# A change to a kernel

A Trainium2 kernel in Tile. Each change is traced through the code before it is run; then its result is given, and at the end why.

## The inputs

The reference program's inputs, by name, type and shape:

~~~text
x: float32 [64, 128, 256]
ctx_1024: float32 [64, 128, 256]
L0_xattn_Wq: float32 [256, 16]
L0_xattn_bq: float32 [16]
L0_xattn_Wout: float32 [256, 256]
L0_xattn_bout: float32 [256]
L0_ffn_w_gate: float32 [704, 256]
L0_ffn_w_up: float32 [704, 256]
L0_ffn_w_down: float32 [256, 704]
~~~

## The kernel

This version passes the check below. Parts that the changes do not touch are left out, as marked.

~~~python
from contextlib import ExitStack
import numpy as np
import concourse.bass as bass
import concourse.bacc as bacc
import concourse.tile as tile
from concourse import mybir
from concourse.bass_utils import run_bass_kernel_spmd
from concourse.masks import make_identity
from concourse._compat import with_exitstack
F32 = mybir.dt.float32
F16 = mybir.dt.float16
BF16 = mybir.dt.bfloat16
I32 = mybir.dt.int32
I16 = mybir.dt.int16
U16 = mybir.dt.uint16
AF = mybir.ActivationFunctionType
ALU = mybir.AluOpType
AX = mybir.AxisListType
PSUM = bass.MemoryType.PSUM
P = 128
D = 256
NF = 704
NB = NF // 16
XB = D // 16
EPS = 1e-5
TINY = 1e-12
XS = 1024.0
MAGIC_PAT = 1.5 * 2.0**29
MAGIC_TWO = 1.5 * 2.0**24
NEG = -3.0e38
GAP = {"PE": 0, "V": 127, "A": 143, "G": 100, "SP": 0}
CROSS = 200
LOOK = 120
class Ring:
    def __init__(self, pool, name, shape, dt, bufs):
        self.pool, self.name, self.shape, self.dt, self.bufs = pool, name, shape, dt, bufs
        self.made = []
    def new(self):
        b = Buf(self, len(self.made))
        self.made.append(b)
        return b
class Buf:
    def __init__(self, ring, n):
        self.ring, self.n, self.ops, self.tile = ring, n, [], None
    @property
    def t(self):
        if self.tile is None:
            r = self.ring
            self.tile = r.pool.tile(r.shape, r.dt, tag=r.name, bufs=r.bufs, name=f"{r.name}_{self.n}")
        return self.tile
class Op:
    __slots__ = ("eng", "cost", "fn", "deps", "succ", "dl", "lat", "n", "left", "end", "bufs", "after")
class Order:
    def __init__(self):
        self.ops, self.last_w, self.readers, self.free, self.rings = [], {}, {}, dict.fromkeys(GAP, 0.0), []
    def ring(self, pool, name, shape, dt, bufs=1):
        r = Ring(pool, name, shape, dt, bufs)
        self.rings.append(r)
        return r
    def op(self, eng, cost, fn, r=(), w=(), dl=1e9, lat=0, after=()):
        o = Op()
        o.eng, o.cost, o.fn, o.dl, o.lat, o.n = eng, cost, fn, dl, lat, len(self.ops)
        o.deps, o.succ, o.end, o.bufs, o.after = set(), [], None, set(), set(after)
        for k in r:
            if k in self.last_w:
                o.deps.add(self.last_w[k])
        for k in w:
            if k in self.last_w:
                o.deps.add(self.last_w[k])
            o.deps.update(self.readers.get(k, ()))
        for k in r:
            self.readers.setdefault(k, set()).add(o)
        for k in w:
            self.last_w[k] = o
            self.readers[k] = set()
        for k in (*r, *w):
            b = k[0] if isinstance(k, tuple) else k
            if isinstance(b, Buf) and b not in o.bufs:
                o.bufs.add(b)
                b.ops.append(o)
        o.deps.discard(o)
        self.ops.append(o)
        return o
    def emit(self):
        for ring in self.rings:
            for b in ring.made:
                first = b.ops[0]
                if b.n:
                    first.after.add(ring.made[b.n - 1].ops[0])
                if b.n >= ring.bufs:
                    first.deps.update(ring.made[b.n - ring.bufs].ops)
                first.deps.discard(first)
        self.rings = []
        todo = self.ops
        for o in todo:
            o.left = 0
            for d in o.deps | o.after:
                if d.end is None:
                    d.succ.append(o)
                    o.left += 1
        order, stack, left = [], [o for o in todo if not o.left], {o: o.left for o in todo}
        while stack:
            o = stack.pop()
            order.append(o)
            for s in o.succ:
                left[s] -= 1
                if not left[s]:
                    stack.append(s)
        assert len(order) == len(todo)
        for o in reversed(order):
            for s in o.succ:
                o.dl = min(o.dl, s.dl - self.gap(o, s) - s.cost)
        avail = {e: [] for e in GAP}
        for o in todo:
            if not o.left:
                avail[o.eng].append(o)
        for _ in range(len(todo)):
            best = None
            for e, lst in avail.items():
                if lst:
                    at = min(max(self.free[e], self.ready(o)) for o in lst)
                    if best is None or at < best[0]:
                        best = (at, e)
            at, e = best
            lst = avail[e]
            o = min(
                (o for o in lst if max(self.free[e], self.ready(o)) <= at + LOOK), key=lambda o: (o.dl, o.n)
            )
            lst.remove(o)
            o.end = max(self.free[e], self.ready(o)) + o.cost
            self.free[e] = o.end
            o.fn()
            for s in o.succ:
                s.left -= 1
                if not s.left:
                    avail[s.eng].append(s)
        self.ops = []
    @staticmethod
    def gap(d, o):
        return d.lat + (GAP[o.eng] if d.eng == o.eng and not d.lat else CROSS)
    def ready(self, o):
        return max((d.end + self.gap(d, o) for d in o.deps), default=0.0)
@with_exitstack
def xattn_ffn(ctx: ExitStack, tc: tile.TileContext, x, xt, cx, wq, bq, wo, bo, wgu, wd, out):
    nc = tc.nc
    PE, V, A, G, SP = nc.tensor, nc.vector, nc.scalar, nc.gpsimd, nc.sync
    const = ctx.enter_context(tc.tile_pool(name="const", bufs=1))
    res = ctx.enter_context(tc.tile_pool(name="res", bufs=1))
    S = Order()
    op = S.op
    WgH = res.tile([P, 2, 11, P], F16, name="WgH")
    WgL = res.tile([P, 2, 11, P], F16, name="WgL")
    WdH = res.tile([P, 2, 11, P], F16, name="WdH")
    WdL = res.tile([P, 2, 6, P], F16, name="WdL")
    O = [res.tile([P, D + 1], F32, name=f"O{g}") for g in range(4)]
    MT = res.tile([P, P], F32, name="MT")
    ident = const.tile([P, P], F32, name="ident")
    make_identity(nc, ident)
    ones = const.tile([P, P], F32, name="ones")
    V.memset(ones, 1.0)
    onesm = const.tile([P, P], F32, name="onesm")
    V.memset(onesm, 1.0 / D)
    sel = const.tile([P, 48], F32, name="sel")
    V.memset(sel, 0.0)
    V.memset(sel[:, 16:17], 1.0 / D)
    c_half = const.tile([P, 1], F32, name="c_half")
    V.memset(c_half, 0.5)
    c_mhalf = const.tile([P, 1], F32, name="c_mhalf")
    V.memset(c_mhalf, -0.5)
    c_eps = const.tile([P, 1], F32, name="c_eps")
    V.memset(c_eps, EPS)
    pidx = const.tile([P, 1], I32, name="pidx")
    G.iota(pidx, pattern=[[0, 1]], base=0, channel_multiplier=1)
    bits_i = const.tile([P, 7], I32, name="bits_i")
    bits = const.tile([P, 7], U16, name="bits")
# ... lines 176 to 178 left out
    gscale = const.tile([P, 1], F32, name="gscale")
    dscale = const.tile([P, 1], F32, name="dscale")
    htiny = const.tile([P, 1], F32, name="htiny")
    uh = const.tile([P, 1], F32, name="uh")
    ug = const.tile([P, 1], F32, name="ug")
    ud = const.tile([P, 1], F32, name="ud")
    warm = const.tile([P, 1], F32, name="warm")
    A.activation(warm, c_half, AF.Sqrt)
    Xi = S.ring(res, "Xi", [P, 4, D], F32, 2)
    X = [Xi.new() for _ in range(2)]
    def load_x(q):
        op("SP", 1460, lambda: SP.dma_start(X[q].t, x[:, q]), w=[(X[q], i) for i in range(4)], lat=1900)
    def skew(W, key, **kw):
        for k in range(7):
            s = 64 >> k
            n = P + s - 1
            op(
                "V",
                220,
                lambda k=k, s=s, n=n: V.copy_predicated(
                    W[:, 0:n], bits[:, k : k + 1].broadcast_to([P, n]), W[:, s : s + n]
                ),
                w=[key],
                **kw,
            )
    def snap1(c):
        V.tensor_scalar(c.bitcast(I16), c.bitcast(I16), MAGIC_PAT, MAGIC_PAT, ALU.add, ALU.subtract)
    def snap2(c):
        V.tensor_scalar(c, c, MAGIC_TWO, MAGIC_TWO, ALU.add, ALU.subtract)
    SLOT = 5450.0
    LC = 3
    MARGIN = 2
    LOADS = "x0 wq bq x1 x2 x3 x4 x5 x6 x7 wg x8 x9 x10 x11 wd c0 x12 x13 x14 x15 c1 c2 c3 c4 wo bo c5 c6 c7 X0 X1"
    TO = 66000.0
    TG = 80000.0
    TW = 62000.0
    def x_rings(pool, tag, n, bufs, many):
        def xr(name, shape, dt, nb=None):
            return S.ring(pool, f"{name}{tag}", shape, dt, min(nb or bufs, many))
        return {
            "neg": xr("neg", [P, n], F32),
            "ssq": xr("ssq", [P, n], F32),
            "cc": xr("cc", [P, n, D], F32, 3),
            "junk": xr("junk", [P, D], BF16, 1),
            "am": xr("am", [P, n, XB], F32),
            "y": xr("y", [P, n], F32),
            "t": xr("tt", [P, n], F32),
            "rz": xr("rz", [P, n, XB], F32),
            "shb": xr("shb", [P, n, XB], BF16),
            "s16": xr("s16", [P, 2, n, XB], F16),
            "z": xr("z", [P, n, D], F32),
            "k": xr("k", [P, n, D], I16),
            "c": xr("c", [P, n, D], BF16),
            "xhl": xr("xhl", [P, n, 2, D], F16),
            "xT": xr("xT", [P, n, 4, P], F16, 4),
        }
    xT_of = {}
    def x_stage(R, q, i0, nt, fast, due):
        g, hq = q % 4, q // 4
        T = {k: r.new() for k, r in R.items()}
        Xq = X[q]
        tiles = range(nt)
        sh = [P, nt, XB]
        def sub(k):
            return T[k].t[:, 0:nt]
        def add(lo, hi):
            def f():
                v = Xq.t[:, i0 + lo : i0 + hi]
                e = V if fast else G
                e.tensor_tensor(v, v, O[g][:, 0:D].unsqueeze(1).broadcast_to([P, hi - lo, D]), ALU.add)
            n = hi - lo
            op(
                "V" if fast else "G",
                (60 + 270 * n) if fast else 576 * n,
                f,
                r=[("O", g)],
                w=[(Xq, i0 + i) for i in range(lo, hi)],
            )
        op(
            "V",
            131,
            lambda: V.tensor_scalar(
                sub("neg"), MT[:, 32 * g + 4 * hq + i0 : 32 * g + 4 * hq + i0 + nt], O[g][:, D : D + 1], -1.0, ALU.add, ALU.mult
            ),
            r=[("O", g), "MT"],
            w=[T["neg"]],
        )
        step = 1 if nt == 1 else 2
        for lo in range(0, nt, step):
            add(lo, lo + step)
        for i in tiles:
            op(
                "A",
                400,
                lambda i=i: A.activation(
                    T["cc"].t[:, i], Xq.t[:, i0 + i], AF.Identity, bias=T["neg"].t[:, i : i + 1]
                ),
                r=[(Xq, i0 + i), T["neg"]],
                w=[(T["cc"], i)],
            )
        for i in tiles:
            op(
                "A",
                400,
                lambda i=i: A.activation(
                    T["junk"].t, T["cc"].t[:, i], AF.Square, accum_out=T["ssq"].t[:, i : i + 1]
                ),
                r=[(T["cc"], i)],
                w=[T["ssq"], T["junk"]],
            )
        ccs = [(T["cc"], i) for i in tiles]
        op(
            "V",
            60 + 270 * nt,
            lambda: V.tensor_reduce(
                sub("am"),
                sub("cc").rearrange("p t (j b) -> p t b j", b=XB),
                AX.X,
                ALU.max,
                apply_absolute_value=True,
            ),
            r=ccs,
            w=[T["am"]],
        )
        ssq, y, t = (lambda: sub("ssq")), (lambda: sub("y")), (lambda: sub("t"))
        if fast:
            op(
                "A",
                300,
                lambda: A.activation(t(), ssq(), AF.Sqrt, bias=c_eps, scale=1.0 / D),
                r=[T["ssq"], "tbl"],
                w=[T["t"]],
            )
            op("V", 75, lambda: V.reciprocal(y(), t()), r=[T["t"]], w=[T["y"]])
            op("V", 72, lambda: V.tensor_scalar(t(), t(), TINY / 4.0, None, ALU.mult), w=[T["t"]])
        else:
            op("V", 72, lambda: V.tensor_scalar(ssq(), ssq(), 1.0 / D, EPS, ALU.mult, ALU.add), w=[T["ssq"]])
            op(
                "V",
# ... lines 318 to 322 left out
            op(
                "V",
                72,
                lambda: V.tensor_scalar(
                    y().bitcast(I32), y().bitcast(I32), -1.0, float(0x5F3759DF), ALU.mult, ALU.add
                ),
                w=[T["y"]],
            )
            for _ in range(3):
# ... lines 332 to 338 left out
                op("V", 73, lambda: V.tensor_tensor(t(), t(), ssq(), ALU.mult), r=[T["ssq"]], w=[T["t"]])
                op(
                    "V",
                    73,
                    lambda: V.scalar_tensor_tensor(y(), t(), 1.5, y(), ALU.add, ALU.mult),
                    r=[T["t"]],
                    w=[T["y"]],
# ... lines 346 to 353 left out
        op(
            "V",
            120,
            lambda: V.scalar_tensor_tensor(
                sub("am"), sub("am"), 1.0 / 24.0, t().unsqueeze(2).broadcast_to(sh), ALU.mult, ALU.max
            ),
            r=[T["t"]],
            w=[T["am"]],
        )
        op("V", 60 + 102 * nt, lambda: V.reciprocal(sub("rz"), sub("am")), r=[T["am"]], w=[T["rz"]])
        op(
            "V",
            130,
            lambda: V.scalar_tensor_tensor(
                sub("am"), sub("am"), XS, y().unsqueeze(2).broadcast_to(sh), ALU.mult, ALU.mult
            ),
            r=[T["y"]],
            w=[T["am"]],
        )
        def s16(e):
            return T["s16"].t[:, e, 0:nt]
        op("A", 147, lambda: A.copy(sub("shb"), sub("am")), r=[T["am"]], w=[T["shb"]])
        op("A", 147, lambda: A.copy(s16(0), sub("shb")), r=[T["shb"]], w=[(T["s16"], 0)])
        op(
            "V",
            130,
            lambda: V.tensor_tensor(s16(1), sub("am"), s16(0), ALU.subtract),
            r=[T["am"], (T["s16"], 0)],
            w=[(T["s16"], 1)],
        )
        for i in tiles:
            def zf(i=i):
                (V if fast else G).tensor_tensor(
                    T["z"].t[:, i].rearrange("p (j b) -> p j b", b=XB),
                    T["cc"].t[:, i].rearrange("p (j b) -> p j b", b=XB),
                    T["rz"].t[:, i].unsqueeze(1).broadcast_to([P, 16, XB]),
                    ALU.mult,
                )
            op("V" if fast else "G", 330 if fast else 687, zf, r=[(T["cc"], i), T["rz"]], w=[(T["z"], i)])
        n = nt * D
        op(
            "A",
            190 + 0.83 * n,
            lambda: A.activation(sub("k"), sub("z"), AF.Identity, bias=c_half),
            r=[(T["z"], i) for i in tiles],
            w=[T["k"]],
        )
        op(
            "A",
            190 + 0.83 * n,
            lambda: A.activation(sub("c"), sub("k"), AF.Identity, bias=c_mhalf),
            r=[T["k"]],
            w=[T["c"]],
        )
        op("V", 70 + 0.26 * n, lambda: snap1(sub("c")), w=[T["c"]])
        op("V", 70 + 0.26 * n, lambda: snap2(sub("c")), w=[T["c"]])
        for e in range(2):
            op(
                "V",
                70 + 0.52 * n,
                lambda e=e: V.tensor_tensor(
                    T["xhl"].t[:, 0:nt, e].rearrange("p t (j b) -> p t j b", b=XB),
                    sub("c").rearrange("p t (j b) -> p t j b", b=XB),
                    s16(e).unsqueeze(2).broadcast_to([P, nt, 16, XB]),
                    ALU.mult,
                ),
                r=[T["c"], (T["s16"], e)],
                w=[(T["xhl"], e)],
            )
        op(
            "SP",
            450 * nt,
            lambda: SP.dma_start_transpose(
                sub("xT").rearrange("p t k n -> p (t k) n"), sub("xhl").rearrange("p t e n -> p (t e n)")
            ),
            r=[(T["xhl"], 0), (T["xhl"], 1)],
            w=[T["xT"]],
            lat=1900,
            dl=due - 2000,
        )
        for i in tiles:
            xT_of[4 * q + i0 + i] = (T["xT"], i)
    R1 = x_rings(res, "i", 1, 2, 2)
    ctx.enter_context(tc.manual_schedule())
    with ExitStack() as ph1:
        rp = ph1.enter_context(tc.tile_pool(name="rp", bufs=1))
        wp = ph1.enter_context(tc.tile_pool(name="wp", bufs=1))
        pp = ph1.enter_context(tc.tile_pool(name="pp", bufs=1, space=PSUM))
        Wg = wp.tile([P, 11, D], F32, name="Wg")
        Wdn = wp.tile([P, 2, NF], F32, name="Wdn")
        Wq = wp.tile([P, 2, 32], F32, name="Wq")
        Bq = wp.tile([P, 1], F32, name="Bq")
        Wo = wp.tile([P, 2, D + 1], F32, name="Wo")
        Bo = wp.tile([P, D + 1], F32, name="Bo")
        pss = pp.tile([P, 512], F32, name="pss")[:, 0:P]
        pmn = pp.tile([P, 512], F32, name="pmn")[:, 0:P]
        pg = pp.tile([P, 512], F32, name="pg")[:, 0:P]
        r_m = S.ring(pp, "pm", [P, 512], F32, 2)
        r_q = S.ring(pp, "pq", [P, 512], F32, 1)
        r_c = S.ring(pp, "pk", [P, 512], F32, 1)
        r_v = S.ring(pp, "pv", [P, 512], F32, 1)
        r_xt = S.ring(rp, "xt", [P, 2, 512], F32, 8)
        r_s = S.ring(rp, "s", [P, 512], F32, 6)
        r_sq = S.ring(rp, "xsq", [P, 2, 512], F32, 5)
# ... lines 458 to 475 left out
        prev, at = (), 0.0
        for n in LOADS.split():
            cost, w, f = loads[n]
            prev = (op("SP", cost, f, w=w, lat=1900, dl=at, after=prev),)
            at += cost
        qT = wp.tile([P, 16, 16, 8], F32, name="qT")
        kT = wp.tile([P, 16, P], F32, name="kT")
        Vn = wp.tile([P, 4, 16, 16], F32, name="Vn")
        def qv(hq):
            return qT[:, 4 * hq : 4 * hq + 4].rearrange("p h b r -> p (h b r)")
        xss, xsqs = {}, {}
        for i in range(16):
# ... lines 488 to 490 left out
            m = r_m.new()
            op("G", 1225, lambda b=b, s=s: G.tensor_tensor(s.t, b.t[:, 0], b.t[:, 1], ALU.add), r=[b], w=[s])
            op("PE", 860, lambda s=s, m=m: PE.matmul(m.t, onesm, s.t, start=True, stop=True), r=[s], w=[m])
            op(
                "V",
                1135,
                lambda b=b, m=m: V.tensor_tensor(
                    b.t, b.t, m.t.unsqueeze(1).broadcast_to([P, 2, 512]), ALU.subtract
                ),
                r=[m],
                w=[b],
            )
            op("A", 950, lambda b=b, u=u: A.activation(u.t, b.t, AF.Square), r=[b], w=[u])
            op("G", 1225, lambda u=u: G.tensor_tensor(u.t[:, 0], u.t[:, 0], u.t[:, 1], ALU.add), w=[u])
            if i % 4 == 3:
                hq = i // 4
                qs = [4 * hq + g for g in range(4)]
                def tiled(dst, lhs, src, first, last):
                    for g in range(4):
                        PE.matmul(
                            dst[32 * g : 32 * g + 32],
                            lhs,
                            src(g),
                            start=first,
                            stop=last,
                            tile_position=(0, 32 * g),
                            skip_group_check=True,
                        )
                def row(k):
                    return sel[:, 16 - k : 48 - k]
                def f_mean(hq=hq):
                    for h in range(4):
                        k = 4 * hq + h
                        tiled(pmn, row(k), lambda g: xss[4 * hq + g].t[:, h * P : (h + 1) * P], k == 0, k == 15)
                def f_q(hq=hq, pq=None):
                    for kt in range(2):
                        tiled(pq.t, Wq[:, kt], lambda g: xts[4 * hq + g].t[:, kt], kt == 0, kt == 1)
                def f_ss(hq=hq):
                    for h in range(4):
                        k = 4 * hq + h
                        tiled(pss, row(k), lambda g: xsqs[4 * hq + g].t[:, 0, h * P : (h + 1) * P], k == 0, k == 15)
# ... lines 532 to 536 left out
        rstd = wp.tile([P, P], F32, name="rstd")
        mrow = wp.tile([P, P], F32, name="mrow")
        op("A", 250, lambda: A.activation(rstd, pss, AF.Sqrt, bias=c_eps), r=["pss"], w=["rstd", "tbl"])
        op("A", 1300, lambda: A.activation(warm, c_half, AF.Exp), w=["tbl"], dl=0.0)
        op("V", 880, lambda: V.reciprocal(rstd, rstd), w=["rstd"])
        for hq in range(4):
            pR = r_m.new()
            def f_R(hq=hq, pR=pR):
                for h in range(4):
                    for g in range(4):
                        k = 32 * g + 4 * hq + h
                        PE.matmul(
                            pR.t[32 * g : 32 * g + 32, h * P : (h + 1) * P],
                            ident[:, k : k + 1].broadcast_to([P, 32]),
                            rstd,
                            start=True,
                            stop=True,
                            tile_position=(0, 32 * g),
                            skip_group_check=True,
                        )
            op("PE", 1180, f_R, r=["rstd"], w=[pR])
# ... lines 558 to 564 left out
            op(
                "A",
                640,
                lambda hq=hq: A.activation(qv(hq), qv(hq), AF.Identity, bias=Bq),
                r=["Bq"],
                w=[("qT", hq)],
# ... lines 571 to 575 left out
        sg = wp.tile([P, 11, XB], F32, name="sg")
        rg = wp.tile([P, 11, XB], F32, name="rg")
        sd = wp.tile([P, 2, NB], F32, name="sd")
        rd = wp.tile([P, 2, NB], F32, name="rd")
        st3 = wp.tile([P, 3], F32, name="st3")
        sq = wp.tile([P, 11, XB], F32, name="sq")
        rown = wp.tile([P, 11], F32, name="rown")
        dg = wp.tile([P, 3, P], F32, name="dg")
        gm = wp.tile([P, 3], F32, name="gm")
        p2 = wp.tile([P, 3], F32, name="p2")
        ip2 = wp.tile([P, 3], F32, name="ip2")
        HgN = wp.tile([P, 2, 11, P], F16, tag="HN", name="HgN")
        LgN = wp.tile([P, 2, 11, P], F16, tag="LN", name="LgN")
        gch = ((0, 4), (4, 8), (8, 11))
        def amax_op(n, dst, src, nb, r, w):
            op(
                "V",
                100 + 1.05 * n,
                lambda: V.tensor_reduce(
                    dst, src.rearrange("p r (j b) -> p r b j", b=nb), AX.X, ALU.max, apply_absolute_value=True
                ),
                r=r,
                w=w,
            )
        for n, (a0, a1) in enumerate(gch):
            amax_op((a1 - a0) * D, sg[:, a0:a1], Wg[:, a0:a1], XB, [("Wg", n)], ["sg"])
        amax_op(1408, sd, Wdn, NB, ["Wd"], ["sd"])
        op("V", 160, lambda: V.tensor_scalar(sg, sg, 1.0 / 24.0, TINY / 4.0, ALU.mult, ALU.max), w=["sg"])
        op("V", 1150, lambda: V.reciprocal(rg, sg), r=["sg"], w=["rg"])
        op("V", 110, lambda: V.tensor_scalar(sd, sd, 1.0 / 24.0, TINY / 4.0, ALU.mult, ALU.max), w=["sd"])
        op("V", 600, lambda: V.reciprocal(rd, sd), r=["sd"], w=["rd"])
        op("V", 240, lambda: V.tensor_reduce(st3[:, 0:1], sg.rearrange("p r b -> p (r b)"), AX.X, ALU.max), r=["sg"], w=["st3"])
        op("V", 150, lambda: V.tensor_reduce(st3[:, 1:2], sd.rearrange("p r b -> p (r b)"), AX.X, ALU.max), r=["sd"], w=["st3"])
        op("V", 240, lambda: V.tensor_tensor(sq, sg, sg, ALU.mult), r=["sg"], w=["sq"])
        op("V", 240, lambda: V.tensor_reduce(rown, sq, AX.X, ALU.add), r=["sq"], w=["rown"])
        op("V", 70, lambda: V.tensor_reduce(st3[:, 2:3], rown, AX.X, ALU.max), r=["rown"], w=["st3"])
        for k in range(3):
            op("V", 130, lambda k=k: V.tensor_scalar(dg[:, k], ident, st3[:, k : k + 1], None, ALU.mult), r=["st3"], w=["dg"])
        pm_w = r_v.new()
        op(
            "PE",
            860,
            lambda: PE.matmul(pm_w.t[:, 0 : 3 * P], ones, dg.rearrange("p k n -> p (k n)"), start=True, stop=True),
            r=["dg"],
            w=[pm_w],
# ... lines 621 to 628 left out
        def ts(dst, src, s1, s2, o0, o1=None):
            if o1 is None:
                return lambda: V.tensor_scalar(dst, src, s1, None, o0)
            return lambda: V.tensor_scalar(dst, src, s1, s2, o0, o1)
        op("V", 70, ts(gm[:, 2:3], gm[:, 2:3], 1024.0 * 576.0 * 16.0, None, ALU.mult), w=["gm"])
# ... lines 634 to 666 left out
            def c():
                return kb.t[:, 0:n].bitcast(BF16)
# ... lines 669 to 681 left out
        def g_view(t, a0, a1):
            return t[:, :, a0:a1, :].rearrange("p h c n -> p c h n")
        for n, (a0, a1) in enumerate(gch):
            sub = Wg[:, a0:a1]
            w4 = sub.rearrange("p c (h n) -> p c h n", n=P)
            m = (a1 - a0) * D
            quant(sub, sg[:, a0:a1], rg[:, a0:a1], XB, ("Wg", n), "sg", "rg")
            op(
                "A",
# ... lines 691 to 704 left out
        def tr(dst, src):
            return lambda: SP.dma_start_transpose(dst.rearrange("p h c n -> p (h c) n"), src())
        op("SP", 2464, tr(WgH, lambda: HgN.rearrange("p h c n -> p (h c n)")), r=["HN"], w=["WgH"], dl=TW, lat=1900)
        op("SP", 2464, tr(WgL, lambda: LgN.rearrange("p h c n -> p (h c n)")), r=["LN"], w=["WgL"], dl=TW, lat=1900)
        quant(Wdn, sd, rd, NB, "Wd", "sd", "rd")
        Hd = {}
        def d_hi():
            Hd["h"] = wp.tile([P, 2, 2 * NF], F16, tag="HN", name="HdN")
            A.copy(Hd["h"][:, :, 0:NF], Wdn)
        def d_lo():
            Hd["l"] = wp.tile([P, 2, 6 * P], F16, tag="LN", name="LdN")
            G.memset(Hd["l"][:, :, NF : 6 * P], 0.0)
            G.tensor_tensor(Hd["l"][:, :, 0:NF], Wdn, Hd["h"][:, :, 0:NF], ALU.subtract)
        op("A", 1370, d_hi, r=[("Wd", 0), ("Wd", 1)], w=["HN"])
        op("V", 435, lambda: V.tensor_copy(Hd["h"][:, :, NF : 2 * NF], Hd["h"][:, :, 0:NF]), w=["HN"])
        op("G", 2900, d_lo, r=[("Wd", 0), ("Wd", 1), "HN"], w=["LN"])
        op("SP", 2464, tr(WdH, lambda: Hd["h"].rearrange("p h n -> p (h n)")), r=["HN"], w=["WdH"], dl=TW + 8000, lat=1900)
        op("SP", 1344, tr(WdL, lambda: Hd["l"].rearrange("p h n -> p (h n)")), r=["LN"], w=["WdL"], dl=TW + 8000, lat=1900)
        for j in range(8):
            ct = cts[j]
            pk = r_c.new()
            def f_k(ct=ct, pk=pk):
                for kt in range(2):
                    for g in range(4):
                        PE.matmul(
                            pk.t[32 * g : 32 * g + 32, 0:256],
                            Wq[:, kt],
                            ct.t[:, kt, g],
                            start=(kt == 0),
                            stop=(kt == 1),
                            tile_position=(0, 32 * g),
                            skip_group_check=True,
                        )
            op("PE", 900, f_k, r=[ct, "Wq"], w=[pk])
            op(
                "A",
                360,
                lambda j=j, pk=pk: A.activation(
                    kT[:, 2 * j : 2 * j + 2].rearrange("p b t -> p (b t)"), pk.t[:, 0:256], AF.Identity, bias=Bq
                ),
                r=[pk, "Bq"],
                w=[("kT", j)],
            )
            def f_g(j=j):
                for b in (2 * j, 2 * j + 1):
                    PE.matmul(pg, kT[:, b], qT[:, :, b, :], start=(b == 0), stop=(b == 15))
            last_g = op("PE", 430, f_g, r=[("kT", j)] + [("qT", h) for h in range(4)], w=["pg"])
        for j in range(8):
            pv = r_v.new()
            def f_v(j=j, pv=pv):
                for b in range(2):
                    PE.transpose(pv.t[:, b * P : (b + 1) * P], kT[:, 2 * j + b], ident)
            op("PE", 430, f_v, r=[("kT", j)], w=[pv], after=(last_g,))
            op(
                "A",
# ... lines 760 to 767 left out
        W = wp.tile([P, 2 * P], F32, name="Wcor")
        C2 = wp.tile([P, P], F32, name="C2")
        C3 = wp.tile([P, P], F32, name="C3")
        ma = wp.tile([P, 8], F32, name="ma")
        mb = wp.tile([P, 8], F32, name="mb")
        mc = wp.tile([P, 8], F32, name="mc")
        V.memset(mc, NEG)
        nbias = wp.tile([P, 1], F32, name="nbias")
        E = wp.tile([P, P], F32, name="E")
        es = wp.tile([P, 1], F32, name="es")
        M = wp.tile([P, 2 * P], F32, name="M")
        Wp = wp.tile([P, 2, D + 1], F32, name="Wp")
        op(
            "V",
            331,
            lambda: V.tensor_copy(
                W.rearrange("p (a s) -> p a s", a=2), pg.unsqueeze(1).broadcast_to([P, 2, P])
            ),
            r=["pg"],
# ... lines 787 to 789 left out
        pc = r_v.new()
        op("PE", 430, lambda: PE.matmul(pc.t[:, 0:P], ones, W[:, 0:P], start=True, stop=True), r=["W"], w=[pc])
        C = lambda: pc.t[:, 0:P]
        op("V", 202, lambda: V.max(ma, C()), r=[pc], w=["ma"])
# ... lines 794 to 801 left out
        op(
            "A",
            293,
            lambda: A.activation(E, C(), AF.Exp, bias=nbias, scale=1.0 / 1024.0),
            r=[pc, "nbias", "tbl"],
            w=["E"],
        )
        op("A", 1300, lambda: A.activation(warm, c_half, AF.Sqrt), w=["tbl"], dl=TO)
        op("V", 202, lambda: V.max(mb, C2), r=["C2"], w=["mb"])
        op("V", 71, lambda: V.tensor_copy(mc[:, 0:4], mb[:, 0:4]), r=["mb"], w=["mc"])
        op("V", 202, lambda: V.match_replace(C3, mc, C2, NEG), r=["mc", "C2"], w=["C3"])
        op(
            "V",
            335,
            lambda: V.scalar_tensor_tensor(
                M.rearrange("p (a s) -> p a s", a=2),
                C3.unsqueeze(1).broadcast_to([P, 2, P]),
                NEG,
                E.unsqueeze(1).broadcast_to([P, 2, P]),
                ALU.is_equal,
                ALU.mult,
# ... lines 823 to 828 left out
        op("V", 69, lambda: V.tensor_scalar(es, es, 0.5, None, ALU.mult), w=["es"])
        op("V", 75, lambda: V.reciprocal(es, es), w=["es"])
        wm = wp.tile([P, 3], F32, name="wm")
        op("V", 600, lambda: V.tensor_reduce(wm[:, 0:2], Wo[:, :, 0:D], AX.X, ALU.add), r=["Wo"], w=["wm"])
        op("V", 330, lambda: V.tensor_reduce(wm[:, 2:3], Bo[:, 0:D], AX.X, ALU.add), r=["Bo"], w=["wm"])
        op("V", 70, lambda: V.tensor_scalar(Wo[:, :, D], wm[:, 0:2], 1.0 / D, None, ALU.mult), r=["wm"], w=["Wo"])
        op(
# ... lines 836 to 841 left out
        for k in range(2):
            pr = r_m.new()
            op(
                "PE",
                860,
                lambda k=k, pr=pr: PE.matmul(pr.t[:, 0 : D + 1], M[:, 0:P], Wo[:, k], start=True, stop=True),
                r=["M", "Wo"],
                w=[pr],
            )
            if k == 0:
                f = lambda pr=pr: A.activation(Wp[:, 0], pr.t[:, 0 : D + 1], AF.Copy, scale=es)
            else:
                f = lambda pr=pr: V.tensor_scalar(Wp[:, 1], pr.t[:, 0 : D + 1], es, None, ALU.mult)
            op("AV"[k], 390, f, r=[pr, "es"], w=[("Wp", k)])
        for g in range(4):
            po = (r_m, r_q, r_m, r_c)[g].new()
            Vg = Vn[:, g].rearrange("p b (r e) -> p e (b r)", e=2)
            for e in range(2):
                op(
                    "PE",
                    860,
                    lambda g=g, e=e, po=po, Vg=Vg: PE.matmul(
                        po.t[:, 0 : D + 1], Vg[:, e], Wp[:, e], start=(e == 0), stop=(e == 1)
                    ),
                    r=["Vn", ("Wp", e)],
                    w=[po],
                )
            op(
                "V",
                336,
                lambda g=g, po=po: V.tensor_tensor(O[g], po.t[:, 0 : D + 1], Bo, ALU.add),
                r=[po, "Bo"],
                w=[("O", g)],
                dl=TG if g < 2 else TG + SLOT,
            )
        x_stage(R1, 0, 0, 1, True, TG)
        x_stage(R1, 0, 1, 1, True, TG + SLOT)
        op("A", 1300, lambda: A.activation(warm, c_half, AF.Silu), w=["tbl"], dl=TG)
        S.emit()
    xs = ctx.enter_context(tc.tile_pool(name="xs", bufs=1))
    hs = ctx.enter_context(tc.tile_pool(name="hs", bufs=1))
    pp2 = ctx.enter_context(tc.tile_pool(name="pp2", bufs=1, space=PSUM))
    T0 = xT_of[0][0].ops[-1].end + 2000.0
    WgHf = WgH.rearrange("p h c n -> p h (c n)")
    WgLf = WgL.rearrange("p h c n -> p h (c n)")
    NG = 2 * NF
    chunks = ((0, 512), (512, 1024), (1024, NG))
    def hr(name, shape, dt, bufs=2):
        return S.ring(hs, name, shape, dt, bufs)
    Q = {
        "g": hr("g", [P, NF], F32),
        "h": hr("h", [P, NF], F32),
        "s": hr("hs", [P, NB], F32),
        "r": hr("hr", [P, NB], F32),
        "hz": hr("hz", [P, NF], F32),
        "sb": hr("hsb", [P, NB], BF16),
        "s16": hr("hs16", [P, 2, NB], F16),
        "k": hr("hk", [P, NF], I16),
        "c": hr("hc", [P, NF], BF16),
        "hl": hr("hl", [P, 2, NF], F16),
        "hT": hr("hT", [P, 11, P], F16, 4),
        "ev": hr("ev", [P, D], F32),
        "pg": S.ring(pp2, "gu", [P, 1536], F32, 2),
        "pd": S.ring(pp2, "pd", [P, 512], F32, 2),
    }
    def hv(t):
        return t.rearrange("p (j b) -> p j b", b=NB)
    def tile_ops(t):
        B = {k: r.new() for k, r in Q.items()}
        xT, xi = xT_of[t]
        t0 = T0 + SLOT * t
        for n, (c0, c1) in enumerate(chunks):
            def f(c0=c0, c1=c1):
                src = xT.t[:, xi]
                ops = [(0, WgHf, 0), (1, WgHf, 1), (0, WgLf, 0), (1, WgLf, 1), (2, WgHf, 0), (3, WgHf, 1)]
                for m, (b, w, k) in enumerate(ops):
                    PE.matmul(B["pg"].t[:, c0:c1], src[:, b], w[:, k, c0:c1], start=(m == 0), stop=(m == 5))
            op("PE", 6 * (c1 - c0) * 0.422, f, r=[xT, "WgH", "WgL"], w=[(B["pg"], n)], dl=t0 + 1200 * n)
        op(
            "A",
            731,
            lambda: A.activation(B["g"].t, B["pg"].t[:, 0:NF], AF.Silu, scale=ug),
            r=[(B["pg"], 0), (B["pg"], 1), "tbl"],
            w=[B["g"]],
        )
        op(
            "V",
            863,
            lambda: V.scalar_tensor_tensor(B["h"].t, B["pg"].t[:, NF:NG], uh, B["g"].t, ALU.mult, ALU.mult),
            r=[(B["pg"], 1), (B["pg"], 2), B["g"]],
            w=[B["h"]],
        )
        op(
            "V",
            802,
            lambda: V.tensor_reduce(
                B["s"].t,
                B["h"].t.rearrange("p (j b) -> p b j", b=NB),
                AX.X,
                ALU.max,
                apply_absolute_value=True,
            ),
            r=[B["h"]],
            w=[B["s"]],
        )
        op("V", 152, lambda: V.tensor_scalar(B["s"].t, B["s"].t, 1.0 / 24.0, htiny, ALU.mult, ALU.max), w=[B["s"]])
        op("V", 344, lambda: V.reciprocal(B["r"].t, B["s"].t), r=[B["s"]], w=[B["r"]])
        op(
            "G",
            1629,
            lambda: G.tensor_tensor(
                hv(B["hz"].t), hv(B["h"].t), B["r"].t.unsqueeze(1).broadcast_to([P, 16, NB]), ALU.mult
            ),
            r=[B["h"], B["r"]],
            w=[B["hz"]],
        )
        op("A", 130, lambda: A.copy(B["sb"].t, B["s"].t), r=[B["s"]], w=[B["sb"]])
        op("A", 130, lambda: A.copy(B["s16"].t[:, 0], B["sb"].t), r=[B["sb"]], w=[(B["s16"], 0)])
        op(
            "V",
            115,
            lambda: V.tensor_tensor(B["s16"].t[:, 1], B["s"].t, B["s16"].t[:, 0], ALU.subtract),
            r=[B["s"], (B["s16"], 0)],
            w=[(B["s16"], 1)],
        )
        op("A", 773, lambda: A.activation(B["k"].t, B["hz"].t, AF.Identity, bias=c_half), r=[B["hz"]], w=[B["k"]])
        op("A", 773, lambda: A.activation(B["c"].t, B["k"].t, AF.Identity, bias=c_mhalf), r=[B["k"]], w=[B["c"]])
        op("V", 252, lambda: snap1(B["c"].t), w=[B["c"]])
        op("V", 252, lambda: snap2(B["c"].t), w=[B["c"]])
        op(
            "V",
            802,
            lambda: V.tensor_tensor(
                B["hl"].t.rearrange("p e (j b) -> p e j b", b=NB),
                hv(B["c"].t).unsqueeze(1).broadcast_to([P, 2, 16, NB]),
                B["s16"].t.unsqueeze(2).broadcast_to([P, 2, 16, NB]),
                ALU.mult,
            ),
            r=[B["c"], (B["s16"], 0), (B["s16"], 1)],
            w=[B["hl"]],
        )
        op(
            "SP",
            1232,
            lambda: SP.dma_start_transpose(B["hT"].t, B["hl"].t.rearrange("p e n -> p (e n)")),
            r=[B["hl"]],
            w=[B["hT"]],
            lat=1900,
        )
        def f_d():
            hT = B["hT"].t
            pd = B["pd"].t[:, 0:D]
            for b in range(11):
                PE.matmul(pd, hT[:, b], WdH[:, :, b], start=(b == 0), stop=False)
            for b in range(5):
                PE.matmul(pd, hT[:, b], WdL[:, :, b], start=False, stop=False)
            PE.matmul(pd, hT[0:64, 5], WdL[0:64, :, 5], start=False, stop=True)
        op("PE", 1853, f_d, r=[B["hT"], "WdH", "WdL"], w=[B["pd"]], dl=t0 + SLOT * LC)
        op(
            "A",
            358,
            lambda: A.activation(B["ev"].t, B["pd"].t[:, 0:D], AF.Copy, scale=ud),
            r=[B["pd"]],
            w=[B["ev"]],
        )
        q, i = divmod(t, 4)
        v = lambda: X[q].t[:, i]
        op("G", 576, lambda: G.tensor_tensor(v(), v(), B["ev"].t, ALU.add), r=[B["ev"]], w=[(X[q], i)])
        op("SP", 370, lambda: SP.dma_start(out[:, q, i], v()), r=[(X[q], i)], dl=t0 + SLOT * (LC + 2), lat=1900)
    Xr = S.ring(xs, "X", [P, 4, D], F32, 6)
    X += [Xr.new() for _ in range(14)]
    R4 = x_rings(xs, "", 4, 2, 9)
    x_stage(R4, 0, 2, 2, False, T0 + 2 * SLOT)
    for q in range(1, 16):
        if q > 1:
            load_x(q)
        x_stage(R4, q, 0, 4, False, T0 + SLOT * (4 * q - MARGIN))
    for t in range(64):
        tile_ops(t)
    S.emit()
_PERM_D = np.arange(D).reshape(XB, 16).T.reshape(-1)
_PERM_F = np.arange(NF).reshape(NB, 16).T.reshape(-1)
def kernel(
    x,
    ctx_1024,
    L0_xattn_Wq,
    L0_xattn_bq,
    L0_xattn_Wout,
    L0_xattn_bout,
    L0_ffn_w_gate,
    L0_ffn_w_up,
    L0_ffn_w_down,
):
    f = lambda a: np.asarray(a)
    x, cx, wq, bq = f(x), f(ctx_1024), f(L0_xattn_Wq), f(L0_xattn_bq)
    wo, bo = f(L0_xattn_Wout), f(L0_xattn_bout)
    wg, wu, wd = f(L0_ffn_w_gate), f(L0_ffn_w_up), f(L0_ffn_w_down)
    c = np.ascontiguousarray
    x_l = c(
        x.reshape(4, 16, 4, 4, 8, XB, 16).transpose(1, 4, 2, 0, 3, 6, 5).reshape(P, 16, 4, D)
    )
    xt_l = c(
# ... lines 1044 to 1046 left out
    def padq(w):
        z = np.zeros((P, 2, 32), w.dtype)
        z[:, :, :16] = w.reshape(2, P, 16).transpose(1, 0, 2)
        return z
    wq_l = padq(wq)
    bq_l = np.zeros((4, 32), bq.dtype)
# ... lines 1053 to 1058 left out
    wgu_l = c(wgu.reshape(11, P, D).transpose(1, 0, 2))
    wd_l = c(wd[_PERM_D][:, _PERM_F].reshape(2, P, NF).transpose(1, 0, 2))
    arrs = {
        "x": x_l,
# ... lines 1063 to 1070 left out
    }
    nc = bacc.Bacc("TRN2", target_bir_lowering=False, num_devices=1)
    aps = {
        k: nc.dram_tensor(f"in_{k}_dram", v.shape, mybir.dt.from_np(v.dtype), kind="ExternalInput").ap()
        for k, v in arrs.items()
    }
    y = nc.dram_tensor("out_0_dram", (P, 16, 4, D), F32, kind="ExternalOutput").ap()
# ... lines 1078 to 1080 left out
    o = r.results[0]["out_0_dram"]
    o = o.reshape(16, 8, 4, 4, 4, 16, XB).transpose(3, 0, 2, 4, 1, 6, 5).reshape(64, 128, D)
    return c(o)
~~~

## The check

Each version is built for the chip and then run in the instruction-level simulator with its race detector on. The run must end, and the outputs must be finite and agree with the reference within bounds. A version can fail by a data race, a semaphore race, a deadlock, NaN or inf, wrong values, a read of memory that it has not written, or a refusal by the build. The simulator fills memory that was never written with NaN and refuses most reads of bytes that still belong to an earlier tile. Tile gives a tile its slot at its first write; tiles of one tag take their slots in the order in which the code first writes them, while other ready work may be reordered; a deadlock over slots is found when the kernel is built.

## Change 1, to the kernel above

~~~diff
--- before.py
+++ after.py
@@ -226,14 +226,12 @@
             "rz": xr("rz", [P, n, XB], F32),
             "shb": xr("shb", [P, n, XB], BF16),
             "s16": xr("s16", [P, 2, n, XB], F16),
-            "z": xr("z", [P, n, D], F32),
             "k": xr("k", [P, n, D], I16),
-            "c": xr("c", [P, n, D], BF16),
             "xhl": xr("xhl", [P, n, 2, D], F16),
             "xT": xr("xT", [P, n, 4, P], F16, 4),
         }
     xT_of = {}
-    def x_stage(R, q, i0, nt, fast, due):
+    def x_stage(R, q, i0, nt, fast, due, alu):
         g, hq = q % 4, q // 4
         T = {k: r.new() for k, r in R.items()}
         Xq = X[q]
@@ -241,15 +239,16 @@
         sh = [P, nt, XB]
         def sub(k):
             return T[k].t[:, 0:nt]
+        def cv():
+            return sub("k").bitcast(BF16)
         def add(lo, hi):
             def f():
                 v = Xq.t[:, i0 + lo : i0 + hi]
-                e = V if fast else G
-                e.tensor_tensor(v, v, O[g][:, 0:D].unsqueeze(1).broadcast_to([P, hi - lo, D]), ALU.add)
+                (V if alu == "V" else G).tensor_tensor(v, v, O[g][:, 0:D].unsqueeze(1).broadcast_to([P, hi - lo, D]), ALU.add)
             n = hi - lo
             op(
-                "V" if fast else "G",
-                (60 + 270 * n) if fast else 576 * n,
+                alu,
+                (60 + 270 * n) if alu == "V" else 650 * n if n == 1 else 613 * n,
                 f,
                 r=[("O", g)],
                 w=[(Xq, i0 + i) for i in range(lo, hi)],
@@ -383,41 +382,40 @@
         )
         for i in tiles:
             def zf(i=i):
-                (V if fast else G).tensor_tensor(
-                    T["z"].t[:, i].rearrange("p (j b) -> p j b", b=XB),
+                (V if alu == "V" else G).tensor_tensor(
+                    T["cc"].t[:, i].rearrange("p (j b) -> p j b", b=XB),
                     T["cc"].t[:, i].rearrange("p (j b) -> p j b", b=XB),
                     T["rz"].t[:, i].unsqueeze(1).broadcast_to([P, 16, XB]),
                     ALU.mult,
                 )
-            op("V" if fast else "G", 330 if fast else 687, zf, r=[(T["cc"], i), T["rz"]], w=[(T["z"], i)])
+            op(alu, 330 if alu == "V" else 687, zf, r=[T["rz"]], w=[(T["cc"], i)])
         n = nt * D
         op(
             "A",
             190 + 0.83 * n,
-            lambda: A.activation(sub("k"), sub("z"), AF.Identity, bias=c_half),
-            r=[(T["z"], i) for i in tiles],
+            lambda: A.activation(sub("k"), sub("cc"), AF.Identity, bias=c_half),
+            r=ccs,
             w=[T["k"]],
         )
         op(
             "A",
             190 + 0.83 * n,
-            lambda: A.activation(sub("c"), sub("k"), AF.Identity, bias=c_mhalf),
-            r=[T["k"]],
-            w=[T["c"]],
-        )
-        op("V", 70 + 0.26 * n, lambda: snap1(sub("c")), w=[T["c"]])
-        op("V", 70 + 0.26 * n, lambda: snap2(sub("c")), w=[T["c"]])
+            lambda: A.activation(cv(), sub("k"), AF.Identity, bias=c_mhalf),
+            w=[T["k"]],
+        )
+        op("V", 70 + 0.26 * n, lambda: snap1(cv()), w=[T["k"]])
+        op("V", 70 + 0.26 * n, lambda: snap2(cv()), w=[T["k"]])
         for e in range(2):
             op(
                 "V",
                 70 + 0.52 * n,
                 lambda e=e: V.tensor_tensor(
                     T["xhl"].t[:, 0:nt, e].rearrange("p t (j b) -> p t j b", b=XB),
-                    sub("c").rearrange("p t (j b) -> p t j b", b=XB),
+                    cv().rearrange("p t (j b) -> p t j b", b=XB),
                     s16(e).unsqueeze(2).broadcast_to([P, nt, 16, XB]),
                     ALU.mult,
                 ),
-                r=[T["c"], (T["s16"], e)],
+                r=[T["k"], (T["s16"], e)],
                 w=[(T["xhl"], e)],
             )
         op(
@@ -433,7 +431,7 @@
         )
         for i in tiles:
             xT_of[4 * q + i0 + i] = (T["xT"], i)
-    R1 = x_rings(res, "i", 1, 2, 2)
+    R1 = x_rings(res, "i", 1, 4, 4)
     ctx.enter_context(tc.manual_schedule())
     with ExitStack() as ph1:
         rp = ph1.enter_context(tc.tile_pool(name="rp", bufs=1))
@@ -874,8 +872,8 @@
                 w=[("O", g)],
                 dl=TG if g < 2 else TG + SLOT,
             )
-        x_stage(R1, 0, 0, 1, True, TG)
-        x_stage(R1, 0, 1, 1, True, TG + SLOT)
+        for i in range(4):
+            x_stage(R1, 0, i, 1, True, TG + i * SLOT, "VVGG"[i])
         op("A", 1300, lambda: A.activation(warm, c_half, AF.Silu), w=["tbl"], dl=TG)
         S.emit()
     xs = ctx.enter_context(tc.tile_pool(name="xs", bufs=1))
@@ -890,10 +888,9 @@
         return S.ring(hs, name, shape, dt, bufs)
     Q = {
         "g": hr("g", [P, NF], F32),
-        "h": hr("h", [P, NF], F32),
+        "h": hr("h", [P, NF], F32, 3),
         "s": hr("hs", [P, NB], F32),
         "r": hr("hr", [P, NB], F32),
-        "hz": hr("hz", [P, NF], F32),
         "sb": hr("hsb", [P, NB], BF16),
         "s16": hr("hs16", [P, 2, NB], F16),
         "k": hr("hk", [P, NF], I16),
@@ -950,10 +947,10 @@
             "G",
             1629,
             lambda: G.tensor_tensor(
-                hv(B["hz"].t), hv(B["h"].t), B["r"].t.unsqueeze(1).broadcast_to([P, 16, NB]), ALU.mult
+                hv(B["h"].t), hv(B["h"].t), B["r"].t.unsqueeze(1).broadcast_to([P, 16, NB]), ALU.mult
             ),
-            r=[B["h"], B["r"]],
-            w=[B["hz"]],
+            r=[B["r"]],
+            w=[B["h"]],
         )
         op("A", 130, lambda: A.copy(B["sb"].t, B["s"].t), r=[B["s"]], w=[B["sb"]])
         op("A", 130, lambda: A.copy(B["s16"].t[:, 0], B["sb"].t), r=[B["sb"]], w=[(B["s16"], 0)])
@@ -964,7 +961,7 @@
             r=[B["s"], (B["s16"], 0)],
             w=[(B["s16"], 1)],
         )
-        op("A", 773, lambda: A.activation(B["k"].t, B["hz"].t, AF.Identity, bias=c_half), r=[B["hz"]], w=[B["k"]])
+        op("A", 773, lambda: A.activation(B["k"].t, B["h"].t, AF.Identity, bias=c_half), r=[B["h"]], w=[B["k"]])
         op("A", 773, lambda: A.activation(B["c"].t, B["k"].t, AF.Identity, bias=c_mhalf), r=[B["k"]], w=[B["c"]])
         op("V", 252, lambda: snap1(B["c"].t), w=[B["c"]])
         op("V", 252, lambda: snap2(B["c"].t), w=[B["c"]])
@@ -1011,11 +1008,10 @@
     Xr = S.ring(xs, "X", [P, 4, D], F32, 6)
     X += [Xr.new() for _ in range(14)]
     R4 = x_rings(xs, "", 4, 2, 9)
-    x_stage(R4, 0, 2, 2, False, T0 + 2 * SLOT)
     for q in range(1, 16):
         if q > 1:
             load_x(q)
-        x_stage(R4, q, 0, 4, False, T0 + SLOT * (4 * q - MARGIN))
+        x_stage(R4, q, 0, 4, False, T0 + SLOT * (4 * q - MARGIN), "G")
     for t in range(64):
         tile_ops(t)
     S.emit()
~~~

### Trace

1. Hunks in order.
- `x_rings`: rings `z` and `c` are dropped.
- `x_stage` gains `alu` and `cv()`, a BF16 view of the I16 tile `k`. The engine of `add` follows `alu`.
- `zf` writes `cc` in place. The I16 rounding reads `cc`. The second activation, `snap1`, `snap2` and the `xhl` products use `cv()`.
- `R1 = x_rings(res, "i", 1, 4, 4)`: more slots per tag in `res`.
- Phase 1 runs four `x_stage` calls on `R1`, with `"VVGG"[i]` and `fast` True.
- `Q`: `h` gets 3 slots and `hz` is dropped. GpSimd scales `h` in place, and the rounding reads `h`.
- The call `x_stage(R4, 0, 2, 2, ...)` is removed, and the q loop passes `"G"`.
No PSUM ring and no hand-written semaphore changes.

2. In-place `zf`. Do earlier readers of `cc` see the scaled data? `op` does `o.deps.update(self.readers.get(k, ()))` for each written key. The Square op reads `(T["cc"], i)` and the `am` reduce reads `ccs`, so with `w=[(T["cc"], i)]` both precede `zf`. The rounding op reads `ccs`, whose last writers are now the `zf` ops, so it is emitted after them and Tile places the waits from the tile accesses. Output and first input have the same rearranged pattern on the same SBUF bytes, which GpSimd may access. No later op needs the unscaled `cc`: `ssq` and `am` are already formed.

3. In-place `A.activation(cv(), sub("k"), ...)`. The read of `T["k"]` left the `r` list, but `w=[T["k"]]` still takes `self.last_w[k]`, the rounding op. I16 and BF16 are both 2 bytes, so element j is read and written at the same address, [P, nt, 256] on both sides. The first write of the `k` tile is the I16 rounding, which covers all of `sub("k")`, so `cv()` reads only written bytes. `snap1` bitcasts the BF16 view back to I16, which gives the same bytes. The chain rounding, conversion, `snap1`, `snap2` is linked by `w=[T["k"]]`, and both products carry `r=[T["k"], ...]`. The Trainium skill does not say whether ScalarE may convert dtype in place; element sizes and addresses match exactly, which leaves a small risk of refusal only.

4. Ring counts of `R1`. `min(nb or bufs, many)` gives 4 for most rings, `cc` min(3,4) = 3, `junk` 1, `xT` min(4,4) = 4. Four stages use `cc` buffers n = 0..3. Buffer 3 has `b.n >= ring.bufs`, so its first op depends on all ops of buffer 0: Identity, Square, reduce, `zf`, rounding. None of these depends on stage 3, so there is no cycle. `xT` buffers 0..3 are read only in phase 2; could a phase-1 write wait on them? With 4 slots for 4 buffers none is reused, and the condition `b.n >= ring.bufs` is never met. That line closes the deadlock suspicion.

5. Tiles 2 and 3 moved to phase 1. `xT_of[4*0 + i0 + 0]` gives keys 0, 1, 2, 3, each `(T["xT"], 0)` with shape [P, 1, 4, P]; `src = xT.t[:, xi]` with xi = 0 is in range. The q loop fills keys 4..63 (q = 15: 60..63). `X[0]` has 4 sub-tiles, loaded as `X0` in `LOADS`; `add` for i0 = 3 touches `Xq.t[:, 3:4]` under key `(Xq, 3)`. `MT[:, 3:4]` and `O[0]` are the columns that the removed call read as `MT[:, 2:4]`. `last_w` persists over `emit`, so the phase-2 residual add on `(X[0], i)` still follows. `R4` now makes 15 buffers per ring; `xT` buffer n ≥ 4 waits on tile ops of q − 4, which do not depend on stage q. Removing the first call only shifts n down by one.

6. Activation table key. All four phase-1 stages are `fast` and read `"tbl"` in their Sqrt. The last writer is the `warm` Sqrt. The Silu `warm` op writes `"tbl"` afterwards and so depends on all four readers. GpSimd with `fast` True runs only `add` and `zf`, both SBUF operands. The fast and slow paths both yield `y` as the inverse root and `t` as the floor; the slow tail is left out and is not judged here.

7. In-place `h`. The `s` reduce reads `B["h"]`; the GpSimd op writes `B["h"]` and so depends on that reader, and on `B["r"]`. The rounding reads `B["h"]` after it. For t = 0, 1, 2 the ring hands out fresh slots; t = 3 waits on all ops of t = 0, and t = 63 on those of t = 60. Those ops precede in the dataflow, so no cycle forms. Nothing else named `hz`, `z` or `T["c"]` remains in the printed lines.

8. SBUF, `res` before, bytes per partition. Weights 3 × 5632 + 3072 = 19968; `O` about 4 × 1056 = 4224; `MT` 512; `Xi` 8192. `R1` before: `cc` 2048, `junk` 512, `z` 2048, `k` 1024, `c` 1024, `xhl` 2048, `xT` 2048, small rings about 700: about 11450. `R1` after: `cc` 3072, `junk` 512, `k` 2048, `xhl` 4096, `xT` 4096, small rings 4 × (4×32 + 64 + 64 + 32 + 64) = 1408: about 15230. Growth is about 3.8 KiB, held through phase 1.

9. Does phase 1 still fit? Printed `wp`: `Wg` 11264, `Wdn` 5632, `Wo` 2056, `Bo` 1028, `qT` 8192, `kT` 8192, `Vn` 4096, `HN` 5632, `LN` 5632, `Wp` 2056, `dg` 1536, `W` and `M` 2048, five of 512 (`rstd`, `mrow`, `C2`, `C3`, `E`) 2560, scales about 2800, rest about 700: about 63400. Printed `rp`: `xt` 32768, `s` 12288, `xsq` 20480 = 65536. `const` about 2500; `res` about 48100. Sum about 179500 bytes. The Trainium skill page "SBUF — State Buffer" gives about 208 KiB usable, 212992 bytes, leaving about 33 KB for the rings of `cts` and of `quant`. Those lines are left out, so the total cannot be formed.

10. Phase 2. `xs` loses `z` 2 × 4096 and `c` 2 × 2048 = 12288. `hs` loses `hz` 5632 and gains 2816 for `h`. The net change is about −11 KiB after the `res` growth, so space shrinks there. PSUM rings are untouched in both phases.

11. Weighing. No printed line shows an unordered access, an unwritten read or a slot cycle. The riskiest new access is the in-place I16 to BF16 activation on `k`, closed by `w=[T["k"]]` and equal element sizes; next is the in-place `zf`, closed by the readers rule in `op`. The open items are the phase-1 space total and a possible refusal of the in-place conversion, both leading to H and neither certain. The version is expected to pass.

Verdict before the run: it passes the check (chance of passing: 77 in 100).

### Result

The version deadlocked.

~~~text
DeadlockException: Deadlock detected!
Tile cc_5_1537 (needed by I-1538, InstActivation from kernel.py::272) is waiting for a slot of tag 'cc' of pool 'xs' (bufs=3); all of that tag's slots are held by cc_2_1273, cc_3_1378, cc_4_1473.
Tile gu_8_1644 (needed by I-1645, InstMatmult from kernel.py::915) is waiting for a slot of tag 'gu' of pool 'pp2' (bufs=2); all of that tag's slots are held by gu_6_1542, gu_7_1597.
If the tiles on a line above must be live at the same time, raise bufs= for their tag or give some of them another tag.
  line 1074, in kernel: with tile.TileContext(nc) as tc:
~~~

## Trying a fix

The first line says that `cc_5`, the buffer of q = 6, waits in an Identity activation for one of the 3 `cc` slots, held by `cc_2` to `cc_4`; the second says that a matmul waits for a `gu` slot. In `emit` only `b.ops[0]`, the Identity of i = 0, depends on the ops of buffer n - 3. Those of i = 1 to 3 write other keys, `(T["cc"], i)`, so one can be emitted first, likely before the rounding of `cc_2`. The change made that rounding, on ScalarE too, the last reader of `cc`, in place of `zf`. In ScalarE's order it then stands behind the activation that waits for it, as does the Silu that would free `gu_6`. A repair can hold every op of a buffer behind its first. `emit` is the place, since `gu` and `xhl` have split keys too.

~~~diff
--- before.py
+++ after.py
@@ -91,4 +91,6 @@
                     first.deps.update(ring.made[b.n - ring.bufs].ops)
                 first.deps.discard(first)
+                for o in b.ops[1:]:
+                    o.after.add(first)
         self.rings = []
         todo = self.ops
~~~

Every op of buffer n now follows `b.ops[0]`, which follows all ops of buffer n - bufs, so no printed ring can be touched before its slot's last user is emitted. The edges run forward in creation order, and the printed first ops need nothing from their siblings, so no cycle is expected at the assert. Deadlines move through `succ`, which alters the order in both phases. Slot counts and space stay as they are; a fault hidden behind the deadlock is the main risk. Chance of passing: 86 in 100.

The patched version passed the check.

The run confirms that holding each buffer's later ops behind its first ends the deadlock, and that no second fault showed; the patched version was not run on a chip. It does not show which sibling came early. The last reader of `gu_6` is the VectorE product into `h`, which needs the Silu's result, so the Silu is needed to free `gu_6` but does not free it alone. The patch cures the fault and mends split keys in all rings alike. It gives up emitting a sibling before `b.ops[0]`, also in buffers that reuse no slot, and keeps the whole change.

## Why change 1 failed

Tile assigns a slot at the first write in emitted order, and the ScalarE queue is strict FIFO by the Trainium skill page "PSUM — Partial Sum Buffer". Under `tc.manual_schedule()`, where each engine keeps the order in which its instructions are emitted, a release that stands behind the write waiting for it on one queue never comes.

The passing kernel had the same `emit`. There the rounding read `z`, and `zf` on GpSimd was the last reader of `cc`. That shorter lifetime and the schedule likely protected these lines, not an edge.

On a chip. The build stops while the instructions are being ordered, so no program exists and nothing reaches a chip.

The trace in hindsight. Step 4 tested `cc` only for `R1`: "its first op depends on all ops of buffer 0". With nt = 1 each buffer has one first writer, so that held. But "That line closes the deadlock suspicion" is false beyond `R1`, since the line says nothing of the rings of `R4`. Step 5 took only `xT` from `R4`, and no step visited the `cc` ring there. It was assumed that the first op in program order is also the first emitted.

Step 2 saw the rounding read `ccs` but checked data order only, not that the release of `cc` had moved to ScalarE, the engine that asks for the next slot. Step 11's "No printed line shows an unordered access, an unwritten read or a slot cycle" is false for the cycle.

The byte sums of steps 8 to 10 recount correctly, except that step 8's growth, about 3780 bytes, is about 3.7 KiB and not 3.8, and that the printed tiles of `const` in step 9 come to about 2150 bytes and not 2500; nothing rests on either. The patched version keeps the in-place conversion and the same space, and the build accepted both.

To carry over. When a change moves a ring buffer's last reader onto the engine that first writes the buffer that reuses its slot, check that every possible first writer, sub-keys included, is emitted after that reader. Do this for each ring instance, not only the one with a single sub-tile.
